# Finding each window's first edge: the sampled search and row gathers replaced by one-hot row selection on the TensorEngine, with matching changes to constants, semaphores, scratch layout and input loading

A Trainium2 kernel in raw Bass, reviewed for correctness before it was run.

## The reference

~~~python
import numpy as np
import jax
import jax.numpy as jnp
def _softmax(x, axis=-1):
    return jax.nn.softmax(x, axis=axis)
def _gelu(x):
    return jax.nn.gelu(x, approximate=True)
def _silu(x):
    return jax.nn.silu(x)
def _sigmoid(x):
    return jax.nn.sigmoid(x)
def _layernorm(x, axis=-1, eps=1e-05):
    m = jnp.mean(x, axis=axis, keepdims=True)
    v = jnp.var(x, axis=axis, keepdims=True)
    return (x - m) / jnp.sqrt(v + eps)
def _scatter_add(tgt, idx, src, axis=0):
    return tgt.at[idx].add(src)
def _segment_sum(src, seg, n):
    return jax.ops.segment_sum(src, seg, n)
kernel_name = 'mk_gnn_resnorm_d1_gnn_r32_53ad30'
def setup_inputs(seed: int=0):
    np.random.seed(seed)
    _w = jnp.asarray
    def _rec_inputs():
        import jax
        import jax.numpy as jnp
        _gk = jax.random.key(seed)
        x = -0.0005121 + 1.001 * jax.random.normal(jax.random.fold_in(_gk, 1), (3125, 64), jnp.float32)
        _s = jax.random.randint(jax.random.fold_in(_gk, 2), (25000,), 0, 3125, jnp.int32)
        _d = jax.random.randint(jax.random.fold_in(_gk, 3), (25000,), 0, 3125, jnp.int32)
        _loop = jnp.arange(3125, dtype=jnp.int32)
        src = jnp.concatenate([_s, _d, _loop])
        dst = jnp.concatenate([_d, _s, _loop])
        _o = jnp.argsort(dst, stable=True)
        src = src[_o]
        dst = dst[_o]
        edge_weight1 = 0.000614103 + 0.999867 * jax.random.normal(jax.random.fold_in(_gk, 12), (53125, 1), jnp.float32)
        return (x, src, dst, edge_weight1)
    x, src, dst, edge_weight1 = _rec_inputs()
    def _L0_gnn_setup():
        import jax, jax.numpy as jnp
        import numpy as np
        N_NODES = 50000
        N_EDGES = 25000
        IN_C, HID_C, OUT_C = (64, 128, 64)
        def _mp_layer(x, src, dst, edge_attr, W, b):
            n = x.shape[0]
            loops = jnp.arange(n, dtype=src.dtype)
            src2 = jnp.concatenate([src, loops])
            dst2 = jnp.concatenate([dst, loops])
            ea2 = jnp.concatenate([edge_attr, jnp.zeros((n, edge_attr.shape[1]), dtype=edge_attr.dtype)], axis=0)
            x_i = x[dst2]
            x_j = x[src2]
            msg = jnp.concatenate([x_i, x_j, ea2], axis=1) @ W + b
            agg = jax.ops.segment_sum(msg, dst2, num_segments=n)
            return jax.nn.relu(agg)
        key = jax.random.key(seed)
        k = jax.random.split(key, 8)
        x = jax.random.normal(k[0], (N_NODES, IN_C), dtype=jnp.float32)
        edge_index = jax.random.randint(k[1], (2, N_EDGES), 0, N_NODES, dtype=jnp.int64)
        edge_attr = jax.random.normal(k[2], (N_EDGES, 1), dtype=jnp.float32)
        s1 = 1.0 / np.sqrt(2 * IN_C + 1)
        s2 = 1.0 / np.sqrt(2 * HID_C + 1)
        W1 = jax.random.uniform(k[3], (2 * IN_C + 1, HID_C), jnp.float32, -s1, s1)
        b1 = jax.random.uniform(k[4], (HID_C,), jnp.float32, -s1, s1)
        W2 = jax.random.uniform(k[5], (2 * HID_C + 1, OUT_C), jnp.float32, -s2, s2)
        b2 = jax.random.uniform(k[6], (OUT_C,), jnp.float32, -s2, s2)
        return {'x': x, 'edge_index': edge_index, 'edge_attr': edge_attr, 'W1': W1, 'b1': b1, 'W2': W2, 'b2': b2}
    _L0_gnn_all = _L0_gnn_setup()
    _L0_gnn_in = {k: v for k, v in _L0_gnn_all.items() if k in ('W1', 'b1', 'W2', 'b2')}
    del _L0_gnn_all
    return {'x': x, 'src': src, 'dst': dst, 'edge_weight1': edge_weight1, 'L0_gnn_W1': _L0_gnn_in['W1'], 'L0_gnn_b1': _L0_gnn_in['b1'], 'L0_gnn_W2': _L0_gnn_in['W2'], 'L0_gnn_b2': _L0_gnn_in['b2']}
def reference(x, src, dst, edge_weight1, L0_gnn_W1, L0_gnn_b1, L0_gnn_W2, L0_gnn_b2):
    import jax
    import jax.numpy as jnp
    def _L0_gnn_ref(x, edge_index, edge_attr, W1, b1, W2, b2):
        import jax, jax.numpy as jnp
        import numpy as np
        N_NODES = 50000
        N_EDGES = 25000
        IN_C, HID_C, OUT_C = (64, 128, 64)
        def _mp_layer(x, src, dst, edge_attr, W, b):
            n = x.shape[0]
            loops = jnp.arange(n, dtype=src.dtype)
            src2 = jnp.concatenate([src, loops])
            dst2 = jnp.concatenate([dst, loops])
            ea2 = jnp.concatenate([edge_attr, jnp.zeros((n, edge_attr.shape[1]), dtype=edge_attr.dtype)], axis=0)
            x_i = x[dst2]
            x_j = x[src2]
            msg = jnp.concatenate([x_i, x_j, ea2], axis=1) @ W + b
            agg = jax.ops.segment_sum(msg, dst2, num_segments=n)
            return jax.nn.relu(agg)
        src, dst = (edge_index[0], edge_index[1])
        h = _mp_layer(x, src, dst, edge_attr, W1, b1)
        h = jax.nn.relu(h)
        out = _mp_layer(h, src, dst, edge_attr, W2, b2)
        return jax.nn.log_softmax(out, axis=1)
    edge_index = jnp.stack([src, dst])
    x = _layernorm(x + _L0_gnn_ref(x, edge_index, edge_weight1, L0_gnn_W1, L0_gnn_b1, L0_gnn_W2, L0_gnn_b2), axis=-1)
    return x
_drawn_inputs = setup_inputs
def setup_inputs(seed=0):
    import zlib
    import numpy as np
    out = dict(_drawn_inputs(seed))
    spreads = {}
    factors = {}
    for name, (base, spread) in spreads.items():
        noise = np.random.default_rng([zlib.crc32(name.encode()), seed]).standard_normal(out[name].shape)
        drawn = base * np.exp(spread * noise) if base else spread * noise
        out[name] = jnp.asarray(drawn.astype(out[name].dtype))
    for name, factor in factors.items():
        out[name] = (out[name] * factor).astype(out[name].dtype)
    return out
~~~

## The kernel before

This version passed the check below.

Parts that the change does not touch are left out, as marked.

~~~python
import concourse.bass as bass
from concourse import mybir
from contextlib import ExitStack
FP32 = mybir.dt.float32
BF16 = mybir.dt.bfloat16
I32 = mybir.dt.int32
ALU = mybir.AluOpType
ACT = mybir.ActivationFunctionType
AX = mybir.AxisListType
N = 3125
C = 64
HID = 128
Q = 125
G = N // Q
EPS = 1e-5
SLOTS = 128
WD = 5
K = N // WD
J = K // Q
PW = 3 * C
XC = C + 1
XW = 3 * XC
SETS = ((0, 8, 0), (9, 8, 10), (17, 8, 18))
SINGLE = 8
KW = 26
KB = 12
ROUND = 12582912.0
BATCHES = ((0, 6), (6, 12), (12, 16), (16, 19), (19, 22), (22, 25))
def gnn(nc, x, dst, edges, edge_attr, W1, b1, W2, b2, out, E):
    EC = E // Q
    BG = max(b - a for a, b in BATCHES)
    with ExitStack() as ctx:
        def sb(name, shape, dt):
            return ctx.enter_context(nc.sbuf_tensor(name, shape, dt))
        def pb(name, shape, dt):
            return ctx.enter_context(nc.psum_tensor(name, shape, dt))
        def sem(name):
            return ctx.enter_context(nc.semaphore(name))
        se_dram = nc.dram_tensor("se_scratch", [N], FP32, kind="Internal").ap()
# ... lines 40 to 42 left out
        w2c = sb("w2c", [HID, 2 * C], FP32)
        ident = sb("ident", [128, 128], FP32)
        ident16 = sb("ident16", [128, Q], BF16)
        iota2 = sb("iota2", [128, SLOTS, 2], BF16)
# ... lines 47 to 56 left out
        def tail(shape, dt):
            n = 1
            for s in shape[1:]:
                n *= s
            n *= 2 if dt in (FP32, I32) else 1
            free[0] -= n + n % 2
            ap = adj[0:shape[0], free[0] - free[0] % 2:free[0] - free[0] % 2 + n]
            free[0] -= free[0] % 2
            if dt is not BF16:
                ap = ap.bitcast(dt)
            if len(shape) == 3:
                ap = ap.rearrange("p (a b) -> p a b", a=shape[1])
            return ap
        se_w = tail([Q, J, WD], FP32)
        se_junk = tail([Q, J * WD, SLOTS], BF16)
        attrs = tail([Q, J, SLOTS], FP32)
        d_f = tail([Q, J, SLOTS], FP32)
        sums_group = free[0] // (G * Q)
        x_rest = tail([Q, G, C], FP32)
        samp = tail([Q, 1], I32)
        ones = tail([Q, EC], BF16)
        brows = tail([KB, HID + C], FP32)
        brest = tail([KB, 2, HID + C], FP32)
        bpart = tail([KB, 3, HID + C], BF16)
        samp_b = tail([Q, Q], FP32)
        junk = tail([Q, J, EC], BF16)
        cnt1 = tail([Q, J], FP32)
        cnt2 = tail([Q, J], FP32)
        row_idx = tail([Q, J], I32)
        off_idx = tail([Q, J], I32)
        rows = tail([Q, J, EC], I32)
        pairs = tail([Q, J, 2 * SLOTS], I32)
        hi_q = tail([Q, J, SLOTS], FP32)
        lo_f = tail([Q, J, SLOTS], FP32)
        hi_f = tail([Q, J, SLOTS], FP32)
        w_f = tail([Q, J, SLOTS], FP32)
        p_f = tail([Q, J, SLOTS], FP32)
        m_f = tail([Q, J, SLOTS], FP32)
        key_f = tail([Q, J, SLOTS], FP32)
        assert free[0] // (G * Q) > 5 and sums_group > 5 * (J - 1) + 2
        keyl = sb("keyl", [128, G, KW], BF16)
        keyr = sb("keyr", [128, G, KW], BF16)
        ohl = [sb(f"ohl{s}", [128, 5 if s == 0 else 4, Q, 2], BF16) for s in range(3)]
        ohr = [sb(f"ohr{s}", [128, 5 if s == 0 else 4, G * WD, 2], BF16) for s in range(3)]
        x3_flat = sb("x3", [Q, G * XW + 1], BF16)
        x3 = x3_flat[:, 0:G * XW].rearrange("p (g c) -> p g c", g=G)
# ... lines 103 to 142 left out
        MW = C + 2
        BANK_GROUPS = 512 // MW
        NBANK = -(-G // BANK_GROUPS)
        gz_dram = nc.dram_tensor("gz_scratch", [N, C], FP32, kind="Internal").ap()
# ... lines 147 to 167 left out
        g_bw2 = tail([2, C], FP32)
        g_vt = tail([2, Q], FP32)
        g_acc = [pset[b // 2][:, b % 2, :] for b in range(NBANK)]
        assert free[0] >= 0
        deg_ready = sem("deg_ready")
        degs_ready = sem("degs_ready")
        flag_ready = sem("flag_ready")
        g_sems = {n: sem("g_" + n) for n in (
            "loaded", "consts", "idx_ready", "attr_ready0", "attr_ready1", "gathered0", "gathered1",
            "oh_ready0", "oh_ready1", "chunk_done0", "chunk_done1", "dst_ready", "acc_done", "sum_ready",
            "u_ready", "t_ready", "ut_ready", "h_ready", "ht_ready", "zp_ready", "zs_ready", "t1_ready",
            "base_ready", "z_stored", "fin", "fin_act", "out_stored")}
        samp_in = sem("samp_in")
        w_in = sem("w_in")
        b_in = sem("b_in")
        xnat_in = sem("xnat_in")
        rows_in = [sem(f"rows_in{j}") for j in range(J)]
        pairs_in = [sem(f"pairs_in{j}") for j in range(J)]
        attrs_in = [sem(f"attrs_in{j}") for j in range(J)]
        se_out = [sem(f"se_out{j}") for j in range(J)]
        se_in = [sem(f"se_in{j}") for j in range(J)]
        o_out = [sem("o_out0"), sem("o_out1")]
        consts = sem("consts")
        sampb_ready = sem("sampb_ready")
        sampm_ready = sem("sampm_ready")
        rowidx_ready = sem("rowidx_ready")
        off_ready = sem("off_ready")
        key_ready = sem("key_ready")
        keyt_done = sem("keyt_done")
        keys_ready = sem("keys_ready")
        xs_rest = sem("xs_rest")
        xs_ready = sem("xs_ready")
        bchain = sem("bias_chain")
        bw_ready = sem("bw_ready")
        sech = sem("se_chain")
        se_parts = sem("se_parts")
        se_ready = sem("se_ready")
        dch = sem("dve_chain")
# ... lines 206 to 217 left out
        zs_ready = sem("zs_ready")
        z3_ready = sem("z3_ready")
        base_ready = sem("base_ready")
        pch = sem("pool_chain")
        acc2_done = sem("acc2_done")
        acc2_read = sem("acc2_read")
        fch = sem("final_chain")
        fact = sem("final_act")
        at = {}
        block = ctx.enter_context(nc.Block())
        @block.gpsimd
        def _(gp):
            gp.memset(ident[:, :], 0.0).then_inc(consts, 1)
            gp.iota(thr[:, :], [[Q * WD, J]], base=0, channel_multiplier=WD,
                    allow_small_or_imprecise_dtypes=True).then_inc(consts, 1)
            gp.wait_ge(consts, 2)
            gp.affine_select(out=ident[:, :], in_=ident[:, :], compare_op=ALU.not_equal, fill=1.0,
                             base=0, pattern=[[-1, 128]], channel_multiplier=1).then_inc(consts, 1)
            gp.memset(ones[:, :], 1.0).then_inc(consts, 1)
            gp.wait_ge(consts, 4)
            gp.tensor_copy(ident16[:, :], ident[:, 0:Q]).then_inc(consts, 1)
            gp.memset(ones_f[:, :], 1.0)
            gp.iota(iota2[:, :, :], [[1, SLOTS], [0, 2]], base=0, channel_multiplier=0,
                    allow_small_or_imprecise_dtypes=True).then_inc(consts, 1)
            gp.memset(keyl[:, :, SINGLE + 1:SINGLE + 2], 0.0).then_inc(consts, 1)
            gp.memset(keyr[:, :, SINGLE + 1:SINGLE + 2], 0.0).then_inc(consts, 1)
            gp.memset(x3[:, :, C:XC], 1.0).then_inc(consts, 1)
            gp.memset(x3[:, :, XC + C:2 * XC], 0.0).then_inc(consts, 1)
            gp.memset(x3[:, :, 2 * XC + C:3 * XC], 0.0).then_inc(consts, 1)
            gp.wait_ge(rowidx_ready, 1)
            def gather_rows(j):
                gp.indirect_dma_start(rows[:, j, :], None, dst,
                                      bass.IndirectOffsetOnAxis(row_idx[:, j:j + 1], 0)).then_inc(rows_in[j], 16)
            def gather_edges(j):
                gp.wait_ge(off_ready, j + 1)
                gp.indirect_dma_start(pairs[:, j, :], None, edges,
                                      bass.IndirectOffsetOnAxis(off_idx[:, j:j + 1], 0)).then_inc(pairs_in[j], 16)
            def gather_attrs(j):
                gp.indirect_dma_start(attrs[:, j, :], None, edge_attr,
                                      bass.IndirectOffsetOnAxis(off_idx[:, j:j + 1], 0)).then_inc(attrs_in[j], 16)
            for j in range(4):
                gather_rows(j)
            gather_edges(0)
            gather_rows(4)
            gather_attrs(0)
            for j in range(1, J):
                gather_edges(j)
            gp.wait_ge(xs_ready, 1)
            gp.tensor_tensor(x_rest, x_nat[:, :, :], x3[:, :, 0:C], ALU.subtract).then_inc(xs_rest, 1)
            for j in range(1, 3):
                gather_attrs(j)
            gp.wait_ge(xs_ready, 2)
            gp.tensor_tensor(x3[:, :, 2 * XC:2 * XC + C], x_rest, x3[:, :, XC:XC + C], ALU.subtract).then_inc(xs_ready, 1)
            for j in range(3, J):
                gather_attrs(j)
            gp.wait_ge(xnat_in, 16)
            def split_sums(j):
                s0, s1, s2 = (stats[:, 5 * j:5 * j + 5, 3 + 3 * k:6 + 3 * k] for k in range(3))
                v = se[:, 5 * j:5 * j + 5]
                r = se_rest[:, 5 * j:5 * j + 5, :]
                wide = [Q, 5, 3]
                gp.wait_ge(se_in[j], 16)
                gp.tensor_copy(s0, v.unsqueeze(2).broadcast_to(wide)).then_inc(sech, 1)
                gp.wait_ge(sech, 4 * j + 1)
                gp.tensor_tensor(r[:, :, 0], v, s0[:, :, 0], ALU.subtract).then_inc(sech, 1)
                gp.wait_ge(sech, 4 * j + 2)
                gp.tensor_copy(s1, r[:, :, 0:1].broadcast_to(wide)).then_inc(sech, 1)
                gp.wait_ge(sech, 4 * j + 3)
                gp.tensor_tensor(r[:, :, 1], r[:, :, 0], s1[:, :, 0], ALU.subtract).then_inc(sech, 1)
                gp.wait_ge(sech, 4 * j + 4)
                gp.tensor_copy(s2, r[:, :, 1:2].broadcast_to(wide)).then_inc(se_parts, 1)
            p0, p1, p2 = (bpart[:, k, :] for k in range(3))
            r0, r1 = brest[:, 0, :], brest[:, 1, :]
# ... lines 291 to 304 left out
            for h in range(G + 1):
                if h < G:
                    gp.wait_ge(acc_read, h + 1)
                    if h >= 1:
                        gp.wait_ge(t_ready, h)
                    gp.tensor_scalar(deg[:, h:h + 1], s_sum[:, C:XC], 1.0, None, ALU.add).then_inc(deg_done, 1)
                    gp.tensor_tensor(u[:, 0:C], s_sum[:, 0:C], x_nat[:, h, :], ALU.add)
                    gp.wait_ge(deg_done, h + 1)
                    gp.tensor_copy(stats[:, h, 0:3], deg[:, h:h + 1].broadcast_to([Q, 3]))
                    gp.tensor_tensor(u[:, C:2 * C], x_nat[:, h, :], deg[:, h:h + 1].broadcast_to([Q, C]), ALU.mult).then_inc(u_ready, 1)
                if h == 0:
                    continue
# ... lines 317 to 320 left out
                gp.tensor_copy(z3[:, d, 0:C], zs[:, 0:C]).then_inc(pch, 1)
                gp.tensor_tensor(t1[:, :], zs[:, C:2 * C], deg[:, d:d + 1].broadcast_to([Q, C]), ALU.mult).then_inc(pch, 1)
                gp.wait_ge(pch, n + 1)
                gp.tensor_tensor(zr[:, :], zs[:, 0:C], z3[:, d, 0:C], ALU.subtract).then_inc(pch, 1)
                gp.wait_ge(pch, n + 2)
                gp.tensor_tensor(t2[:, :], t1[:, :], zs[:, 0:C], ALU.add).then_inc(pch, 1)
                gp.wait_ge(pch, n + 3)
                gp.tensor_copy(z3[:, d, C:2 * C], zr[:, :]).then_inc(pch, 1)
                gp.wait_ge(pch, n + 5)
                gp.tensor_tensor(z3[:, d, 2 * C:3 * C], zr[:, :], z3[:, d, C:2 * C], ALU.subtract).then_inc(z3_ready, 1)
                gp.wait_ge(pch, n + 4)
                gp.tensor_tensor(base[:, d, :], t2[:, :], zs[:, 2 * C:3 * C], ALU.add).then_inc(base_ready, 1)
                n += 5
            gp.wait_ge(flag_ready, 1)
# ... lines 335 to 337 left out
            with gp.If(missed):
                gp.memset(g_free[:, 0:1], 0.0).then_inc(g_sems["base_ready"], 1)
                gp.memset(g_free[:, 1:2], 0.0).then_inc(g_sems["z_stored"], 16)
                gp.memset(g_zero[:, :], 0.0).then_inc(g_sems["consts"], 1)
                gp.memset(g_msg[:, C + 1:C + 2], 1.0).then_inc(g_sems["consts"], 1)
                gp.iota(g_iota[:, :], [[1, N]], base=0, channel_multiplier=0,
                        allow_small_or_imprecise_dtypes=True).then_inc(g_sems["consts"], 1)
                gp.wait_ge(g_sems["loaded"], 16 * 6)
                for layer, table in ((0, x), (1, gz_dram)):
                    if layer:
                        gp.wait_ge(g_sems["z_stored"], 16 * (G + 1))
                    with gp.Fori(0, EC) as c:
                        gp.wait_ge(g_sems[f"chunk_done{layer}"], c + 1)
                        gp.tensor_copy(g_idx[:, :], g_edges[:, bass.ds(c, 1), 0]).then_inc(g_sems["idx_ready"], 1)
                        gp.wait_ge(g_sems["idx_ready"], c + 1 + layer * EC)
                        gp.tensor_copy(g_msg[:, C:C + 1], g_attr[:, bass.ds(c, 1)]).then_inc(g_sems[f"attr_ready{layer}"], 1)
                        gp.indirect_dma_start(g_msg[:, 0:C], None, table,
                                              bass.IndirectOffsetOnAxis(g_idx[:, 0:1], 0)).then_inc(g_sems[f"gathered{layer}"], 16)
                    if layer == 0:
                        with gp.Fori(0, G) as g:
                            gp.wait_ge(g_sems["t1_ready"], g + 1)
                            gp.tensor_tensor(base[:, bass.ds(g, 1), :], t1[:, :].unsqueeze(1), zs[:, 2 * C:3 * C].unsqueeze(1), ALU.add)\
                              .then_inc(g_sems["base_ready"], 1)
        @block.vector
        def _(dve):
            chain = [0]
            def link(ins):
                chain[0] += 1
                ins.then_inc(dch, 1)
                dve.wait_ge(dch, chain[0])
            dve.wait_ge(samp_in, 16)
            dve.tensor_copy(samp_b, samp.broadcast_to([Q, Q])).then_inc(sampb_ready, 1)
            dve.wait_ge(consts, 3)
            dve.tensor_reduce(bmask[:, :], ident[0:KB, 0:KB].rearrange("p (a b) -> p b a", b=3), AX.X, ALU.add)\
               .then_inc(bchain, 1)
            dve.wait_ge(sampm_ready, 1)
            dve.wait_ge(consts, 4)
            for j in range(J):
                ins = dve.scalar_tensor_tensor(out=junk[:, j, 0:Q], in0=acc[0:Q, 0:Q], scalar=thr[:, j:j + 1],
                                               in1=ones[:, 0:Q], op0=ALU.is_lt, op1=ALU.mult,
                                               accum_out=cnt1[:, j:j + 1])
            link(ins)
            dve.tensor_scalar(row_idx, cnt1, -1.0, 0.0, ALU.add, ALU.max).then_inc(rowidx_ready, 1)
            dve.wait_ge(rowidx_ready, 1)
            def offset(j):
                dve.wait_ge(rows_in[j], 16)
                link(dve.scalar_tensor_tensor(out=junk[:, j, :], in0=rows[:, j, :], scalar=thr[:, j:j + 1],
                                              in1=ones[:, :], op0=ALU.is_lt, op1=ALU.mult,
                                              accum_out=cnt2[:, j:j + 1]))
                dve.scalar_tensor_tensor(out=off_idx[:, j:j + 1], in0=row_idx[:, j:j + 1], scalar=float(EC),
                                         in1=cnt2[:, j:j + 1], op0=ALU.mult, op1=ALU.add).then_inc(off_ready, 1)
            for j in range(J - 1):
                offset(j)
            def keys(a, b):
                for j in range(a, b):
                    dve.wait_ge(pairs_in[j], 16)
                    ins = dve.tensor_scalar(d_f[:, j, :], pairs[:, j, 1::2], thr[:, j:j + 1], None, ALU.subtract)
                srcs = pairs[:, a:b, 0::2]
                dve.tensor_scalar(hi_q[:, a:b, :], srcs, 1.0 / Q, 0.5 / Q - 0.5, ALU.mult, ALU.add)
                link(ins)
                link(dve.scalar_tensor_tensor(out=w_f[:, a:b, :], in0=d_f[:, a:b, :], scalar=-float(WD - 1),
                                              in1=d_f[:, a:b, :], op0=ALU.add, op1=ALU.mult))
                link(dve.tensor_scalar(hi_f[:, a:b, :], hi_q[:, a:b, :], ROUND, ROUND, ALU.add, ALU.subtract))
                dve.tensor_scalar(p_f[:, a:b, :], w_f[:, a:b, :], 0.0, 8192.0, ALU.is_gt, ALU.mult)
                link(dve.scalar_tensor_tensor(out=m_f[:, a:b, :], in0=hi_f[:, a:b, :], scalar=float(WD),
                                              in1=d_f[:, a:b, :], op0=ALU.mult, op1=ALU.add))
                dve.scalar_tensor_tensor(out=lo_f[:, a:b, :], in0=hi_f[:, a:b, :], scalar=-float(Q), in1=srcs,
                                         op0=ALU.mult, op1=ALU.add)
                dve.tensor_tensor(key_f[:, a:b, :], m_f[:, a:b, :], p_f[:, a:b, :], ALU.add).then_inc(key_ready, 1)
            def attr_sums(j, r0, r1):
                dve.wait_ge(attrs_in[j], 16)
                for r in range(r0, r1):
                    dve.scalar_tensor_tensor(out=se_junk[:, j * WD + r, :], in0=d_f[:, j, :], scalar=float(r),
                                             in1=attrs[:, j, :], op0=ALU.is_equal, op1=ALU.mult,
                                             accum_out=se_w[:, j, r:r + 1]).then_inc(se_ready, 1)
            def onehots(g, s):
                w0, n, k0 = SETS[s]
                n = n // 2 + (s == 0)
                if g >= 1:
                    dve.wait_ge(built[s], g)
                    if s == 0:
                        dve.wait_ge(built[3], g)
                for oh, key in ((ohl, keyl), (ohr, keyr)):
                    ins = dve.tensor_tensor(
                        out=oh[s][:, :, :, :],
                        in0=iota2[:, 0:Q, :].unsqueeze(1).broadcast_to([128, n, Q, 2]),
                        in1=key[:, g, k0:k0 + 2 * n].rearrange("p (q o k) -> p q o k", o=1, k=2)
                        .broadcast_to([128, n, Q, 2]),
                        op=ALU.is_equal)
                ins.then_inc(oh_ready[s], 1)
            keys(0, 1)
            offset(J - 1)
            dve.wait_ge(consts, 11)
            dve.wait_ge(keys_ready, 1)
            for s in range(3):
                onehots(0, s)
            for s in range(3):
                onehots(1, s)
            attr_sums(0, 0, WD)
            keys(1, J)
            for s in range(2):
                onehots(2, s)
            for h in range(G):
                dve.wait_ge(acc_done, h + 1)
                if h >= 1:
                    dve.wait_ge(u_ready, h)
                dve.tensor_reduce(s_sum[:, :], acc[0:Q, 0:XW].rearrange("p (t c) -> p c t", t=3), AX.X, ALU.add)\
                   .then_inc(acc_read, 1)
                if h + 2 < G:
                    onehots(h + 2, 2)
                if h == 0:
# ... lines 449 to 453 left out
                    dve.scalar_tensor_tensor(out=bw[:, :], in0=bpart[:, 2, :], scalar=bmask[:, 2:3], in1=r1,
                                             op0=ALU.mult, op1=ALU.add).then_inc(bw_ready, 1)
                if h + 3 == 5:
                    dve.wait_ge(keys_ready, 3)
# ... lines 458 to 523 left out
            with dve.If(missed):
                chain = [0]
                def link(ins):
                    chain[0] += 1
                    ins.then_inc(g_sems["fin"], 1)
                    dve.wait_ge(g_sems["fin"], chain[0])
                dve.wait_ge(g_sems["consts"], 3)
                dve.wait_ge(g_sems["loaded"], 16 * 6)
                for layer in range(2):
                    with dve.Fori(0, EC) as c:
                        dve.wait_ge(g_sems[f"chunk_done{layer}"], c + 1)
                        dve.tensor_copy(g_dst[:, :], g_edges[:, bass.ds(c, 1), 1]).then_inc(g_sems["dst_ready"], 1)
                        dve.wait_ge(g_sems["dst_ready"], c + 1 + layer * EC)
                        dve.tensor_scalar(g_onehot[:, :], g_iota[:, :], g_dst[:, 0:1], None, ALU.is_equal)\
                           .then_inc(g_sems[f"oh_ready{layer}"], 1)
# ... lines 539 to 545 left out
                    if layer == 0:
                        with dve.Fori(0, G) as g:
# ... lines 548 to 557 left out
                            dve.scalar_tensor_tensor(out=t1[:, :], in0=dense[0:Q, C:2 * C], scalar=g_v[:, 0:1],
                                                     in1=zs[:, 0:C], op0=ALU.mult, op1=ALU.add).then_inc(g_sems["t1_ready"], 1)
                dve.wait_ge(g_sems["base_ready"], G + 1)
                bc = lambda t: t[:, :].unsqueeze(2).broadcast_to([Q, G, C])
                link(dve.tensor_tensor(go[:, :, :], g_sum[:, :, 0:C], base[:, :, :], ALU.add))
                link(dve.tensor_scalar(go[:, :, :], go[:, :, :], 0.0, None, ALU.max))
                link(dve.tensor_reduce(gm[:, :], go[:, :, :], AX.X, ALU.max))
                link(dve.tensor_tensor(go[:, :, :], go[:, :, :], bc(gm), ALU.subtract))
                dve.wait_ge(g_sems["fin_act"], 1)
                link(dve.tensor_reduce(gs[:, :], ge[:, :, :], AX.X, ALU.add))
                dve.wait_ge(g_sems["fin_act"], 2)
                link(dve.tensor_tensor(go[:, :, :], go[:, :, :], bc(gw), ALU.subtract))
                link(dve.tensor_tensor(go[:, :, :], go[:, :, :], x_nat[:, :, :], ALU.add))
                link(dve.tensor_reduce(gm[:, :], go[:, :, :], AX.X, ALU.add))
                link(dve.tensor_scalar(gm[:, :], gm[:, :], 1.0 / C, None, ALU.mult))
                link(dve.tensor_tensor(go[:, :, :], go[:, :, :], bc(gm), ALU.subtract))
                dve.wait_ge(g_sems["fin_act"], 3)
                link(dve.tensor_reduce(gs[:, :], ge[:, :, :], AX.X, ALU.add))
                dve.wait_ge(g_sems["fin_act"], 4)
                link(dve.reciprocal(gm[:, :], gw[:, :]))
                link(dve.tensor_tensor(ge[:, :, :], go[:, :, :], bc(gm), ALU.mult))
        @block.scalar
        def _(act):
            act.preload_act_table_set("natural_log_exp_and_others")
            act.wait_ge(xnat_in, 16)
            act.activation(x3[:, :, 0:C], x_nat[:, :, :], ACT.Copy).then_inc(xs_ready, 1)
            def copy_keys(key, bank, g0, n):
                src = bank.rearrange("p (g k) -> p g k", g=n)
                act.activation(key[:, g0:g0 + n, 0:9], src[:, :, 0:9], ACT.Copy)
                return act.activation(key[:, g0:g0 + n, 10:26], src[:, :, 9:25], ACT.Copy)
            act.wait_ge(keyt_done, 1)
            copy_keys(keyl, acc[:, 0:Q], 0, 5)
            copy_keys(keyr, acc[:, Q:2 * Q], 0, 5).then_inc(keys_ready, 1)
            act.wait_ge(xs_rest, 1)
            act.activation(x3[:, :, XC:XC + C], x_rest, ACT.Copy).then_inc(xs_ready, 1)
            def evacuate(g, s):
                if g == sums_group and s == 0:
# ... lines 595 to 597 left out
                if s == 3:
                    w0 = SINGLE * WD
                    act.activation(adj4[0:Q, g, :, w0:w0 + WD],
                                   dense[0:Q, 0:G * WD].rearrange("p (h e) -> p h e", h=G), ACT.Copy)\
# ... lines 602 to 658 left out
                    act.wait_ge(g_sems["z_stored"], 16 * (g + 1))
                    act.activation(zs[:, :], dense[0:Q, 0:3 * C], ACT.Copy).then_inc(g_sems["zs_ready"], 1)
                act.wait_ge(g_sems["fin"], 4)
                act.activation(ge[:, :, :], go[:, :, :], ACT.Exp).then_inc(g_sems["fin_act"], 1)
                act.wait_ge(g_sems["fin"], 5)
                act.activation(gw[:, :], gs[:, :], ACT.Ln).then_inc(g_sems["fin_act"], 1)
                act.wait_ge(g_sems["fin"], 10)
                act.activation(ge[:, :, :], go[:, :, :], ACT.Square).then_inc(g_sems["fin_act"], 1)
                act.wait_ge(g_sems["fin"], 11)
                act.activation(gw[:, :], gs[:, :], ACT.Sqrt, scale=1.0 / C, bias=EPS).then_inc(g_sems["fin_act"], 1)
        @block.tensor
        def _(pe):
            pe.wait_ge(consts, 3)
            pe.wait_ge(sampb_ready, 1)
            pe.matmul(acc[0:Q, 0:Q], samp_b, ident[0:Q, 0:Q], start=True, stop=True).then_inc(sampm_ready, 1)
            pe.wait_ge(rowidx_ready, 1)
            pe.wait_ge(key_ready, 1)
            pe.transpose(acc[:, 0:Q], lo_f[:, 0, :], ident[0:Q, 0:Q])
            pe.transpose(acc[:, Q:2 * Q], key_f[:, 0, :], ident[0:Q, 0:Q]).then_inc(keyt_done, 1)
            def build(g, s):
                if g >= 1:
                    pe.wait_ge(evac[s], g)
                pe.wait_ge(oh_ready[s], g + 1)
                for i in range(8):
                    ins = pe.matmul(
                        pset[s][0:Q, i // 4, 0:4 * WD * G].rearrange("p (h e) -> p h e", h=G)[:, :, i % 4 * WD:(i % 4 + 1) * WD],
                        ohl[s][:, i // 2, :, i % 2], ohr[s][:, i // 2, :, i % 2], start=True, stop=True)
                ins.then_inc(built[s], 1)
            def build_single(g):
# ... lines 688 to 713 left out
            for g in range(-1, G + 1):
# ... lines 715 to 753 left out
                if d:
# ... lines 755 to 758 left out
                    pe.matmul(dense[:, 256:256 + Q], w1c[:, :], ut[:, :], start=True, stop=False)
                    pe.matmul(dense[:, 256:256 + Q], bw[:, 0:HID], vt[:, :], start=False, stop=True).then_inc(h_ready, 1)
                if l:
                    layer1(g, 17, G)
# ... lines 763 to 773 left out
                if d:
                    pe.wait_ge(ht_ready, h + 1)
                    pe.matmul(dense[0:Q, 0:2 * C], ht[:, :], w2c[:, :], start=True, stop=True)
                    pe.matmul(dense[0:Q, 2 * C:3 * C], vt[:, :], bw[:, HID:HID + C], start=True, stop=True).then_inc(zp_ready, 1)
            layer2(1, 8, G - 2)
            layer2(2, 0, G - 2)
# ... lines 780 to 782 left out
            for g in range(3, G):
# ... lines 784 to 786 left out
                if g == BATCHES[0][1]:
                    pe.wait_ge(deg_ready, 1)
                    pe.wait_ge(zs_ready, G)
                    pe.matmul(dense[0:1, 0:1], deg_sum[:, :], ones_f[:, :], start=True, stop=True).then_inc(degs_ready, 1)
            pe.wait_ge(flag_ready, 1)
            pe.wait_ge(o_out[0], 16 * ((len(BATCHES) + 1) // 2))
            pe.wait_ge(o_out[1], 16 * (len(BATCHES) // 2))
            missed = pe.value_load(flag[0:1, 0:1], min_val=0, max_val=1)
            with pe.If(missed):
                pe.wait_ge(g_sems["consts"], 3)
                pe.wait_ge(g_sems["loaded"], 16 * 6)
                for layer in range(2):
# ... lines 799 to 812 left out
                    for b in range(NBANK):
                        ins = pe.matmul(g_acc[b][:, :], g_zero[:, 0:128], g_zero[:, :], start=False, stop=True)
                    ins.then_inc(g_sems["acc_done"], 1)
                    if layer == 0:
                        with pe.Fori(0, G) as g:
                            pe.wait_ge(g_sems["u_ready"], 2 * g + 2)
                            pe.transpose(dense[:, 0:Q], u[:, :], ident[0:Q, 0:Q])
                            pe.transpose(dense[0:2, Q:2 * Q], g_v[:, :], ident[0:Q, 0:Q]).then_inc(g_sems["t_ready"], 1)
                            pe.wait_ge(g_sems["ut_ready"], g + 1)
                            pe.matmul(dense[:, 256:256 + Q], w1c[:, :], ut[:, :], start=True, stop=False)
                            pe.matmul(dense[:, 256:256 + Q], g_bw1, g_vt, start=False, stop=True).then_inc(g_sems["h_ready"], 1)
                            pe.wait_ge(g_sems["ht_ready"], g + 1)
                            pe.matmul(dense[0:Q, 0:2 * C], ht[:, :], w2c[:, :], start=True, stop=True)
                            pe.matmul(dense[0:Q, 2 * C:3 * C], g_vt, g_bw2, start=True, stop=True).then_inc(g_sems["zp_ready"], 1)
        @block.sync
        def _(sp):
            with nc.allow_non_contiguous_dma(reason="one target per partition"):
                sp.dma_start(samp, dst[:, 0:1]).then_inc(samp_in, 16)
            sp.dma_start(x_nat[:, :, :], x.rearrange("(g q) c -> q g c", q=Q)).then_inc(xnat_in, 16)
            sp.dma_start(w1c[0:C, :], W1[C:2 * C, :]).then_inc(w_in, 16)
            sp.dma_start(w1c[C:2 * C, :], W1[0:C, :]).then_inc(w_in, 16)
            sp.dma_start(w2c[:, 0:C], W2[HID:2 * HID, :]).then_inc(w_in, 16)
            sp.dma_start(w2c[:, C:2 * C], W2[0:HID, :]).then_inc(w_in, 16)
            for col, n, b, w in ((0, HID, b1, W1[2 * C:2 * C + 1, :]), (HID, C, b2, W2[2 * HID:2 * HID + 1, :])):
                sp.dma_start(brows[0:3, col:col + n], b.rearrange("(a n) -> a n", a=1).broadcast_to([3, n])).then_inc(b_in, 16)
                sp.dma_start(brows[3:KB, col:col + n], w.broadcast_to([KB - 3, n])).then_inc(b_in, 16)
            with nc.allow_non_contiguous_dma(reason="one number per node"):
                for j in range(J):
                    sp.wait_ge(se_ready, (j + 1) * WD)
                    sp.dma_start(se_dram[j * Q * WD:(j + 1) * Q * WD].rearrange("(p r) -> p r", r=WD), se_w[:, j, :])\
                      .then_inc(se_out[j], 16)
                    sp.wait_ge(se_out[j], 16)
                    sp.dma_start(se[:, 5 * j:5 * j + 5],
                                 se_dram[j * Q * WD:(j + 1) * Q * WD].rearrange("(g q) -> q g", q=Q))\
                      .then_inc(se_in[j], 16)
            for i, (a, b) in enumerate(BATCHES):
                sp.wait_ge(fch, at["stored", i])
                sp.dma_start(out[a * Q:b * Q, :].rearrange("(g q) c -> q g c", q=Q),
                             f_v[i % 2][:, 0:b - a, :]).then_inc(o_out[i % 2], 16)
            sp.wait_ge(flag_ready, 1)
            sp.wait_ge(o_out[0], 16 * ((len(BATCHES) + 1) // 2))
            sp.wait_ge(o_out[1], 16 * (len(BATCHES) // 2))
            missed = sp.value_load(flag[0:1, 0:1], min_val=0, max_val=1)
            with sp.If(missed):
                sp.dma_start(g_edges[:, :, :], edges[0:E, :].rearrange("(p j) t -> p j t", p=Q)).then_inc(g_sems["loaded"], 16)
                sp.dma_start(g_attr[:, :], edge_attr[0:E, 0].rearrange("(p j) -> p j", p=Q)).then_inc(g_sems["loaded"], 16)
                for t, b, w in ((g_bw1, b1, W1[2 * C:2 * C + 1, :]), (g_bw2, b2, W2[2 * HID:2 * HID + 1, :])):
                    sp.dma_start(t[0:1, :], b.rearrange("(a n) -> a n", a=1)).then_inc(g_sems["loaded"], 16)
                    sp.dma_start(t[1:2, :], w).then_inc(g_sems["loaded"], 16)
                with sp.Fori(0, G) as g:
                    sp.wait_ge(g_sems["zs_ready"], g + 1)
                    sp.dma_start(gz_dram[bass.ds(g * Q, Q), :], zs[:, 0:C]).then_inc(g_sems["z_stored"], 16)
                sp.wait_ge(g_sems["fin"], 13)
                sp.dma_start(out.rearrange("(g q) c -> q g c", q=Q), ge[:, :, :]).then_inc(g_sems["out_stored"], 16)
                sp.wait_ge(g_sems["out_stored"], 16)
def kernel(x, src, dst, edge_weight1, L0_gnn_W1, L0_gnn_b1, L0_gnn_W2, L0_gnn_b2):
    import numpy as _np
    import concourse.bacc as _bacc
    from concourse import mybir as _mybir
    from concourse.bass_utils import run_bass_kernel_spmd as _run
    nc = _bacc.Bacc("TRN2", target_bir_lowering=False, num_devices=1)
    E = src.shape[0]
    arrays, args = {}, []
    edges = _np.stack([_np.asarray(src), _np.asarray(dst)], axis=1)
    edges = _np.concatenate([edges, _np.full((128, 2), N, edges.dtype)], axis=0)
    dst_rows = _np.asarray(dst).reshape(Q, -1)
    attr = _np.concatenate([_np.asarray(edge_weight1)[:, 0], _np.zeros(128, _np.float32)])[:, None]
    for name, a in (("x", x), ("dst", dst_rows), ("edges", edges), ("edge_attr", attr), ("W1", L0_gnn_W1), ("b1", L0_gnn_b1),
                    ("W2", L0_gnn_W2), ("b2", L0_gnn_b2)):
        a = _np.ascontiguousarray(a)
        arrays[f"in_{name}"] = a
        args.append(nc.dram_tensor(f"in_{name}", a.shape, _mybir.dt.from_np(a.dtype), kind="ExternalInput").ap())
    out = nc.dram_tensor("out_0", [N, C], _mybir.dt.float32, kind="ExternalOutput").ap()
    gnn(nc, *args, out, E)
    r = _run(nc, [arrays], core_ids=[0])
    return r.results[0]["out_0"]
~~~

## The change

The kernel must find, for each of 625 five-node windows, the first edge in the sorted target list. The new version loads the whole list as 125 rows of 425, each preceded by its own first target and the next row's. It builds a one-hot row selector per block of windows and lets an fp32 matmul deliver both the selected row and its base edge number to PSUM. This removes five indirect row gathers and a round trip from the start of the kernel. The load of `x` is split so that its larger part is issued after the first edge gather.

~~~diff
--- before.py
+++ after.py
@@ -22,8 +22,9 @@
 XW = 3 * XC
 SETS = ((0, 8, 0), (9, 8, 10), (17, 8, 18))
 SINGLE = 8
 KW = 26
+XA = 8
 KB = 12
 ROUND = 12582912.0
 BATCHES = ((0, 6), (6, 12), (12, 16), (16, 19), (19, 22), (22, 25))
 def gnn(nc, x, dst, edges, edge_attr, W1, b1, W2, b2, out, E):
@@ -72,20 +73,22 @@
         attrs = tail([Q, J, SLOTS], FP32)
         d_f = tail([Q, J, SLOTS], FP32)
         sums_group = free[0] // (G * Q)
         x_rest = tail([Q, G, C], FP32)
-        samp = tail([Q, 1], I32)
+        dst_rows = tail([Q, EC + 2], I32)
+        rows_f = tail([Q, EC + 1], FP32)
+        edge_of = tail([Q, J, 2], FP32)
+        block_of = tail([Q, J], FP32)
+        iota5 = tail([Q, Q], FP32)
+        past = tail([Q, J, Q], FP32)
+        pick = tail([Q, J, Q], FP32)
         ones = tail([Q, EC], BF16)
         brows = tail([KB, HID + C], FP32)
         brest = tail([KB, 2, HID + C], FP32)
         bpart = tail([KB, 3, HID + C], BF16)
-        samp_b = tail([Q, Q], FP32)
         junk = tail([Q, J, EC], BF16)
-        cnt1 = tail([Q, J], FP32)
         cnt2 = tail([Q, J], FP32)
-        row_idx = tail([Q, J], I32)
         off_idx = tail([Q, J], I32)
-        rows = tail([Q, J, EC], I32)
         pairs = tail([Q, J, 2 * SLOTS], I32)
         hi_q = tail([Q, J, SLOTS], FP32)
         lo_f = tail([Q, J, SLOTS], FP32)
         hi_f = tail([Q, J, SLOTS], FP32)
@@ -176,22 +179,23 @@
             "loaded", "consts", "idx_ready", "attr_ready0", "attr_ready1", "gathered0", "gathered1",
             "oh_ready0", "oh_ready1", "chunk_done0", "chunk_done1", "dst_ready", "acc_done", "sum_ready",
             "u_ready", "t_ready", "ut_ready", "h_ready", "ht_ready", "zp_ready", "zs_ready", "t1_ready",
             "base_ready", "z_stored", "fin", "fin_act", "out_stored")}
-        samp_in = sem("samp_in")
+        dst_in = sem("dst_in")
         w_in = sem("w_in")
         b_in = sem("b_in")
         xnat_in = sem("xnat_in")
-        rows_in = [sem(f"rows_in{j}") for j in range(J)]
         pairs_in = [sem(f"pairs_in{j}") for j in range(J)]
         attrs_in = [sem(f"attrs_in{j}") for j in range(J)]
         se_out = [sem(f"se_out{j}") for j in range(J)]
         se_in = [sem(f"se_in{j}") for j in range(J)]
         o_out = [sem("o_out0"), sem("o_out1")]
         consts = sem("consts")
-        sampb_ready = sem("sampb_ready")
-        sampm_ready = sem("sampm_ready")
-        rowidx_ready = sem("rowidx_ready")
+        pick_consts = sem("pick_consts")
+        rowsf_ready = sem("rowsf_ready")
+        pick_ready = sem("pick_ready")
+        rows_done = sem("rows_done")
+        pickch = sem("pick_chain")
         off_ready = sem("off_ready")
         key_ready = sem("key_ready")
         keyt_done = sem("keyt_done")
         keys_ready = sem("keys_ready")
@@ -226,16 +230,22 @@
         at = {}
         block = ctx.enter_context(nc.Block())
         @block.gpsimd
         def _(gp):
+            gp.iota(iota5, [[WD, Q]], base=0, channel_multiplier=0,
+                    allow_small_or_imprecise_dtypes=True).then_inc(pick_consts, 1)
+            gp.iota(block_of, [[Q * WD, J]], base=0, channel_multiplier=0,
+                    allow_small_or_imprecise_dtypes=True).then_inc(pick_consts, 1)
+            gp.iota(rows_f[:, EC:EC + 1], [[0, 1]], base=0, channel_multiplier=EC,
+                    allow_small_or_imprecise_dtypes=True).then_inc(pick_consts, 1)
+            gp.iota(thr[:, :], [[Q * WD, J]], base=0, channel_multiplier=WD,
+                    allow_small_or_imprecise_dtypes=True).then_inc(pick_consts, 1)
+            gp.memset(ones[:, :], 1.0).then_inc(pick_consts, 1)
             gp.memset(ident[:, :], 0.0).then_inc(consts, 1)
-            gp.iota(thr[:, :], [[Q * WD, J]], base=0, channel_multiplier=WD,
-                    allow_small_or_imprecise_dtypes=True).then_inc(consts, 1)
-            gp.wait_ge(consts, 2)
+            gp.wait_ge(consts, 1)
             gp.affine_select(out=ident[:, :], in_=ident[:, :], compare_op=ALU.not_equal, fill=1.0,
                              base=0, pattern=[[-1, 128]], channel_multiplier=1).then_inc(consts, 1)
-            gp.memset(ones[:, :], 1.0).then_inc(consts, 1)
-            gp.wait_ge(consts, 4)
+            gp.wait_ge(consts, 2)
             gp.tensor_copy(ident16[:, :], ident[:, 0:Q]).then_inc(consts, 1)
             gp.memset(ones_f[:, :], 1.0)
             gp.iota(iota2[:, :, :], [[1, SLOTS], [0, 2]], base=0, channel_multiplier=0,
                     allow_small_or_imprecise_dtypes=True).then_inc(consts, 1)
@@ -243,23 +253,16 @@
             gp.memset(keyr[:, :, SINGLE + 1:SINGLE + 2], 0.0).then_inc(consts, 1)
             gp.memset(x3[:, :, C:XC], 1.0).then_inc(consts, 1)
             gp.memset(x3[:, :, XC + C:2 * XC], 0.0).then_inc(consts, 1)
             gp.memset(x3[:, :, 2 * XC + C:3 * XC], 0.0).then_inc(consts, 1)
-            gp.wait_ge(rowidx_ready, 1)
-            def gather_rows(j):
-                gp.indirect_dma_start(rows[:, j, :], None, dst,
-                                      bass.IndirectOffsetOnAxis(row_idx[:, j:j + 1], 0)).then_inc(rows_in[j], 16)
             def gather_edges(j):
                 gp.wait_ge(off_ready, j + 1)
                 gp.indirect_dma_start(pairs[:, j, :], None, edges,
                                       bass.IndirectOffsetOnAxis(off_idx[:, j:j + 1], 0)).then_inc(pairs_in[j], 16)
             def gather_attrs(j):
                 gp.indirect_dma_start(attrs[:, j, :], None, edge_attr,
                                       bass.IndirectOffsetOnAxis(off_idx[:, j:j + 1], 0)).then_inc(attrs_in[j], 16)
-            for j in range(4):
-                gather_rows(j)
             gather_edges(0)
-            gather_rows(4)
             gather_attrs(0)
             for j in range(1, J):
                 gather_edges(j)
             gp.wait_ge(xs_ready, 1)
@@ -269,9 +272,9 @@
             gp.wait_ge(xs_ready, 2)
             gp.tensor_tensor(x3[:, :, 2 * XC:2 * XC + C], x_rest, x3[:, :, XC:XC + C], ALU.subtract).then_inc(xs_ready, 1)
             for j in range(3, J):
                 gather_attrs(j)
-            gp.wait_ge(xnat_in, 16)
+            gp.wait_ge(xnat_in, 32)
             def split_sums(j):
                 s0, s1, s2 = (stats[:, 5 * j:5 * j + 5, 3 + 3 * k:6 + 3 * k] for k in range(3))
                 v = se[:, 5 * j:5 * j + 5]
                 r = se_rest[:, 5 * j:5 * j + 5, :]
@@ -364,30 +367,38 @@
             def link(ins):
                 chain[0] += 1
                 ins.then_inc(dch, 1)
                 dve.wait_ge(dch, chain[0])
-            dve.wait_ge(samp_in, 16)
-            dve.tensor_copy(samp_b, samp.broadcast_to([Q, Q])).then_inc(sampb_ready, 1)
-            dve.wait_ge(consts, 3)
+            dve.wait_ge(dst_in, 16)
+            dve.tensor_copy(rows_f[:, 0:EC], dst_rows[:, 2:EC + 2]).then_inc(rowsf_ready, 1)
+            dve.wait_ge(pick_consts, 3)
+            dve.tensor_tensor(edge_of, dst_rows[:, 0:2].unsqueeze(1).broadcast_to([Q, J, 2]),
+                              block_of.unsqueeze(2).broadcast_to([Q, J, 2]), ALU.subtract).then_inc(pickch, 1)
+            dve.wait_ge(pickch, 1)
+            def pick_row(j):
+                dve.tensor_scalar(past[:, j, :], iota5, edge_of[:, j, 1:2], None, ALU.is_gt).then_inc(pickch, 1)
+                dve.wait_ge(pickch, j + 2)
+                dve.scalar_tensor_tensor(out=pick[:, j, :], in0=iota5, scalar=edge_of[:, j, 0:1],
+                                         in1=past[:, j, :], op0=ALU.is_gt, op1=ALU.subtract).then_inc(pick_ready, 1)
+            def row_bank(j):
+                return pset[j // 2][0:Q, j % 2, :]
+            def offset(j):
+                dve.wait_ge(rows_done, j + 1)
+                link(dve.scalar_tensor_tensor(out=junk[:, j, :], in0=row_bank(j)[:, 0:EC], scalar=thr[:, j:j + 1],
+                                              in1=ones[:, :], op0=ALU.is_lt, op1=ALU.mult,
+                                              accum_out=cnt2[:, j:j + 1]))
+                dve.scalar_tensor_tensor(out=off_idx[:, j:j + 1], in0=row_bank(j)[:, EC:EC + 1], scalar=1.0,
+                                         in1=cnt2[:, j:j + 1], op0=ALU.mult, op1=ALU.add).then_inc(off_ready, 1)
+            pick_row(0)
+            pick_row(1)
+            dve.wait_ge(pick_consts, 5)
+            offset(0)
+            for j in range(2, J):
+                pick_row(j)
+            dve.wait_ge(consts, 2)
             dve.tensor_reduce(bmask[:, :], ident[0:KB, 0:KB].rearrange("p (a b) -> p b a", b=3), AX.X, ALU.add)\
                .then_inc(bchain, 1)
-            dve.wait_ge(sampm_ready, 1)
-            dve.wait_ge(consts, 4)
-            for j in range(J):
-                ins = dve.scalar_tensor_tensor(out=junk[:, j, 0:Q], in0=acc[0:Q, 0:Q], scalar=thr[:, j:j + 1],
-                                               in1=ones[:, 0:Q], op0=ALU.is_lt, op1=ALU.mult,
-                                               accum_out=cnt1[:, j:j + 1])
-            link(ins)
-            dve.tensor_scalar(row_idx, cnt1, -1.0, 0.0, ALU.add, ALU.max).then_inc(rowidx_ready, 1)
-            dve.wait_ge(rowidx_ready, 1)
-            def offset(j):
-                dve.wait_ge(rows_in[j], 16)
-                link(dve.scalar_tensor_tensor(out=junk[:, j, :], in0=rows[:, j, :], scalar=thr[:, j:j + 1],
-                                              in1=ones[:, :], op0=ALU.is_lt, op1=ALU.mult,
-                                              accum_out=cnt2[:, j:j + 1]))
-                dve.scalar_tensor_tensor(out=off_idx[:, j:j + 1], in0=row_idx[:, j:j + 1], scalar=float(EC),
-                                         in1=cnt2[:, j:j + 1], op0=ALU.mult, op1=ALU.add).then_inc(off_ready, 1)
-            for j in range(J - 1):
+            for j in range(1, J):
                 offset(j)
             def keys(a, b):
                 for j in range(a, b):
                     dve.wait_ge(pairs_in[j], 16)
@@ -425,10 +436,9 @@
                         .broadcast_to([128, n, Q, 2]),
                         op=ALU.is_equal)
                 ins.then_inc(oh_ready[s], 1)
             keys(0, 1)
-            offset(J - 1)
-            dve.wait_ge(consts, 11)
+            dve.wait_ge(consts, 9)
             dve.wait_ge(keys_ready, 1)
             for s in range(3):
                 onehots(0, s)
             for s in range(3):
@@ -578,9 +588,9 @@
                 link(dve.tensor_tensor(ge[:, :, :], go[:, :, :], bc(gm), ALU.mult))
         @block.scalar
         def _(act):
             act.preload_act_table_set("natural_log_exp_and_others")
-            act.wait_ge(xnat_in, 16)
+            act.wait_ge(xnat_in, 32)
             act.activation(x3[:, :, 0:C], x_nat[:, :, :], ACT.Copy).then_inc(xs_ready, 1)
             def copy_keys(key, bank, g0, n):
                 src = bank.rearrange("p (g k) -> p g k", g=n)
                 act.activation(key[:, g0:g0 + n, 0:9], src[:, :, 0:9], ACT.Copy)
@@ -667,12 +677,15 @@
                 act.wait_ge(g_sems["fin"], 11)
                 act.activation(gw[:, :], gs[:, :], ACT.Sqrt, scale=1.0 / C, bias=EPS).then_inc(g_sems["fin_act"], 1)
         @block.tensor
         def _(pe):
-            pe.wait_ge(consts, 3)
-            pe.wait_ge(sampb_ready, 1)
-            pe.matmul(acc[0:Q, 0:Q], samp_b, ident[0:Q, 0:Q], start=True, stop=True).then_inc(sampm_ready, 1)
-            pe.wait_ge(rowidx_ready, 1)
+            pe.wait_ge(rowsf_ready, 1)
+            pe.wait_ge(pick_consts, 3)
+            for j in range(J):
+                pe.wait_ge(pick_ready, j + 1)
+                pe.matmul(pset[j // 2][0:Q, j % 2, 0:EC + 1], pick[:, j, :], rows_f, start=True, stop=True)\
+                  .then_inc(rows_done, 1)
+            pe.wait_ge(consts, 2)
             pe.wait_ge(key_ready, 1)
             pe.transpose(acc[:, 0:Q], lo_f[:, 0, :], ident[0:Q, 0:Q])
             pe.transpose(acc[:, Q:2 * Q], key_f[:, 0, :], ident[0:Q, 0:Q]).then_inc(keyt_done, 1)
             def build(g, s):
@@ -825,11 +838,13 @@
                             pe.matmul(dense[0:Q, 0:2 * C], ht[:, :], w2c[:, :], start=True, stop=True)
                             pe.matmul(dense[0:Q, 2 * C:3 * C], g_vt, g_bw2, start=True, stop=True).then_inc(g_sems["zp_ready"], 1)
         @block.sync
         def _(sp):
-            with nc.allow_non_contiguous_dma(reason="one target per partition"):
-                sp.dma_start(samp, dst[:, 0:1]).then_inc(samp_in, 16)
-            sp.dma_start(x_nat[:, :, :], x.rearrange("(g q) c -> q g c", q=Q)).then_inc(xnat_in, 16)
+            sp.dma_start(dst_rows, dst).then_inc(dst_in, 16)
+            xg = x.rearrange("(g q) c -> q g c", q=Q)
+            sp.dma_start(x_nat[:, 0:XA, :], xg[:, 0:XA, :]).then_inc(xnat_in, 16)
+            sp.wait_ge(pairs_in[0], 16)
+            sp.dma_start(x_nat[:, XA:G, :], xg[:, XA:G, :]).then_inc(xnat_in, 16)
             sp.dma_start(w1c[0:C, :], W1[C:2 * C, :]).then_inc(w_in, 16)
             sp.dma_start(w1c[C:2 * C, :], W1[0:C, :]).then_inc(w_in, 16)
             sp.dma_start(w2c[:, 0:C], W2[HID:2 * HID, :]).then_inc(w_in, 16)
             sp.dma_start(w2c[:, C:2 * C], W2[0:HID, :]).then_inc(w_in, 16)
@@ -874,9 +889,11 @@
     E = src.shape[0]
     arrays, args = {}, []
     edges = _np.stack([_np.asarray(src), _np.asarray(dst)], axis=1)
     edges = _np.concatenate([edges, _np.full((128, 2), N, edges.dtype)], axis=0)
-    dst_rows = _np.asarray(dst).reshape(Q, -1)
+    first = _np.asarray(dst)[::E // Q][1:]
+    dst_rows = _np.concatenate([_np.concatenate([[-1], first])[:, None], _np.concatenate([first, [N]])[:, None],
+                                _np.asarray(dst).reshape(Q, -1)], axis=1).astype(_np.int32)
     attr = _np.concatenate([_np.asarray(edge_weight1)[:, 0], _np.zeros(128, _np.float32)])[:, None]
     for name, a in (("x", x), ("dst", dst_rows), ("edges", edges), ("edge_attr", attr), ("W1", L0_gnn_W1), ("b1", L0_gnn_b1),
                     ("W2", L0_gnn_W2), ("b2", L0_gnn_b2)):
         a = _np.ascontiguousarray(a)
~~~

## The check

The check is the build for the chip, then a run in the instruction-level simulator with its race detector on. The run must end, and the outputs must be finite and agree with the reference within bounds. The ways it can end:

A. it passes
B. a data race: two accesses to the same memory (SBUF, PSUM or DRAM) that nothing orders, a PSUM bank conflict among them
C. a semaphore race: a wait that different increments can meet, or an increment or clear that is not ordered with a wait and can change what the wait sees
D. deadlock or hang: instructions wait on each other for ever, whether the build finds the cycle, the simulator stops, or the run times out
E. NaN or inf turns up in an output or on the way
F. wrong values: finite, but they differ from the reference by more than the check allows
G. a read of memory that was never written or still holds another tile's data, or an access out of bounds
H. the build refuses the kernel: no space, an operand or instruction that the hardware rules do not allow, or a check of the builder such as low-precision accumulation
I. the chip stops the program with an error

## The review, before the run

**Selection logic.** `pick` is (5p > first[r] − 625j) − (5p > first[r+1] − 625j). That is 1 exactly when first[r] < thr ≤ first[r+1]. The sentinels −1 and N=3125 cover thr=0 and thr=3120, and sorted targets make the row unique. If all 425 entries lie below thr, the offset is (r+1)·425, which is correct. On the host, `first` has 124 entries, so both added columns have 125, and the array is cast to int32.

**Numerics.** One selector entry is 1 and the rest are 0. Values reach 3124 in the rows and 124·425 = 52700 in column `EC`, all exact in fp32. The earlier version already relied on fp32 matmuls of target values.

**PSUM.** Block j uses `pset[j // 2][0:Q, j % 2, :]`, five different banks, with 426 ≤ 512 columns.
- DVE reads bank j after `rows_done >= j+1`, while PE writes other banks.
- The banks are next written by `build(0, s)`, behind `oh_ready[s]`. DVE raises that after every `offset`.
- `offset(J - 1)` now precedes `keys(0, 1)`, so any PE write after `key_ready` is also ordered.
- Each DVE op takes one PSUM tensor input.

**Semaphore counts.**
- `pick_consts`: `iota5`, `block_of` and the `rows_f` column make 3; `thr` and `ones` make 5. DVE waits for 3 and later 5; PE waits for 3.
- `consts`: memset 1, affine_select 2, `ident16` 3, `iota2` 4, two key memsets 6, three `x3` memsets 9. The waits are 1, 2 and 9.
- `pickch`: `edge_of` makes 1, and `pick_row(j)` raises it to j+2 and waits for j+2, called in order 0 to 4.
- `xnat_in`: two loads of 16. Both visible readers wait for 32, which partial increments cannot meet.

**Deadlock.** `offset(0)` needs only matmul 0, which needs `pick_ready` 1. PE's matmul 2 waits for `pick_row(2)`, which follows `offset(0)`. SP's `wait_ge(pairs_in[0], 16)` depends on Pool constants, the target load, DVE and PE, none of which needs the second part of `x` or the weights. ACT waits for all of `x`, but nothing before `pairs_in[0]` waits on ACT.

**Same-engine dependencies.** `edge_of`, `past` and `cnt2` are each followed by a wait before use. `rows_f` is written by DVE in columns 0–424 and by Pool in column 425, disjoint bytes, and PE waits for both. No column is left unwritten.

**Scratch in `adj`.** Taking the tail to start at G·G·Q = 78125, `sums_group` stays 23. The key buffers move by only 36 elements, ending at 48808 instead of 48772, so both assertions hold. Some of the things that moved to earlier groups or are new:
- `bpart` now starts at 62474 (end of group 19). DVE consumes it at h = 0, long before group 19 is evacuated.
- `dst_rows`, `rows_f`, `pick` and `ones` are dead before the first `onehots`.
- `off_idx` moved from group 20 to 60328, in group 19. The late `gather_attrs(4)` still reads it by DMA.

**Least trust.** ACT's write of group 19 must follow completion of that DMA. The completion is observed in `attr_sums(4, ...)`, whose place in the h loop is not shown. The assertion `sums_group > 5 * (J - 1) + 2` fits one row per trip, with j=4 at h = 15 to 19 and look-ahead h+3. The first wait on `attrs_in[4]` then falls at h = 15, when only group 18's one-hots have been issued. Group 19 follows, so the order holds with about one trip of margin. A stale `consts` or `xnat_in` wait in omitted lines is the other unknown, but the constants reach PE through `oh_ready`, so no such wait looks needed.

**Legality.** Mixed int32/fp32 DVE inputs, iota into fp32, `[P,1]` scalars sliced from 3-D views and PSUM input with `accum_out` all have close precedents in the earlier version. Six semaphores replace nine.

Chances: A 88%, B 4%, C 1%, D 2%, E 0.5%, F 1.5%, G 1%, H 1.5%, I 0.5%.

Forecast: A

## The result

The version passed the check. It also gave the right result on a Trainium2 chip.

## Why

**Row selection.** The host puts each row's first target and the next row's first target in front of the row, with −1 and N at the ends. `edge_of` subtracts 625j from both. `pick` is then (5p > first[r] − 625j) − (5p > first[r+1] − 625j).

That is 1 only for the row with first[r] < thr ≤ first[r+1]. For thr = 0 the sentinel −1 selects row 0. For thr = 3120 the sentinel N closes the last row. If all 425 entries lie below thr, the sum is (r+1)·425, the start of the next row. An end sentinel below 3120 would leave the last window (thr = 3120) with no row, and its offset would come out as zero plus a count over zeros.

**The operand is whole.** The matmul sums over all 125 rows, so an unwritten value in `rows_f` would be read even where `pick` is zero. DVE writes columns 0 to 424 (`rowsf_ready`), and Pool writes column 425, which is the third increment of `pick_consts`. PE waits for both with `pe.wait_ge(rowsf_ready, 1)` and `pe.wait_ge(pick_consts, 3)`. A wait of 2 on both PE and DVE would have left column 425 unordered; a wait of 2 on PE alone would still be covered, because `pick_ready` follows DVE's own wait for 3.

**PSUM.** Block j uses `pset[j // 2][0:Q, j % 2, :]`, five different regions of 426 columns. DVE reads block j behind `dve.wait_ge(rows_done, j + 1)`, and PE does not write block j again in this loop.

The next visible writers are the `build` matmuls, behind `pe.wait_ge(oh_ready[s], g + 1)`. DVE raises that semaphore after all five `offset` calls. One shared region for all five blocks would have let PE overwrite a row before DVE had counted it.

**Order without a cycle.** DVE issues `pick_row(0)` and `pick_row(1)`, then `offset(0)`. That waits for matmul 0, which needs `pick_ready` 1 and no later increment of it. PE then stands at matmul 2 until DVE, past `offset(0)`, issues `pick_row(2)`.

SP waits at `sp.wait_ge(pairs_in[0], 16)` before the rest of `x` and the weights. Pool issues `gather_edges(0)` before its `gp.wait_ge(xs_ready, 1)`. DVE and PE need neither `x` nor a weight for that gather. Had Pool waited for `xs_ready` first, SP, Pool and ACT would have waited in a ring.

**Counts.** `consts` now reaches 9: memset, affine_select, `ident16`, `iota2`, two key memsets and three `x3` memsets. `pick_consts` reaches 5. `thr` and `ones` are increments 4 and 5, and DVE waits for 5 before `offset(0)`.

The two loads of `x` give `xnat_in` 32. Both visible waits rose to 32, and Pool's first read of `x_nat` comes after ACT's copy through `xs_ready`. A wait left at 16 would have let ACT copy groups 8 to 24 before they were loaded.

**Scratch.** If the tail starts at G·G·Q = 78125, `off_idx` moves from 64542 to 60328, from group 20 to group 19, and `bpart` now begins at 62474. The last `gather_attrs` still use `off_idx` late. The evacuation into group 19 therefore has to come after them.

Visible code gives one route: `attr_sums` waits on `attrs_in[j]` on DVE, and the one-hots that lead to group 19 are also DVE work. The trip that issues `attr_sums(4, ...)` is in lines left out. The check ran with its race detector on and reported nothing.

**Not settled.** The start of the tail and the margin at group 19 are inferred. The branch under `missed` recomputes the output from `edges`, and nothing shown says whether a run took it, so a right output alone does not prove that the selection was right. No variant with a wait removed was run, so each slip named above is not run.

## On a chip

The run on a Trainium2 chip gave the right result, which does not by itself show that the fp32 selection matmul delivered exact targets and base edge numbers up to 52700: the branch under `missed` recomputes the output from `edges`, and whether it ran is not shown. No skill page states that such a matmul is exact. A simulator pass alone leaves open the real timing: the Trainium skill's page on PSUM says two engines in one bank and quadrant at once raise an error and can corrupt data, and one run shows one timing. Here the five separate regions (banks, as the printed uses of `pset` suggest; its declaration is left out) and the `rows_done` waits keep PE and DVE apart during the selection.

## The review in hindsight

The forecast was right. The deciding steps were the ones done with numbers: the two-comparison proof that `pick` selects one row, including both sentinels; the recount of `consts` to 9 and `pick_consts` to 5; and the observation that "nothing before `pairs_in[0]` waits on ACT", which rules out the ring that the postponed load could have closed.

The review also recomputed the scratch offsets and found that `off_idx` had moved into group 19, which no changed line says directly. It marked this as the place of least trust and fitted a schedule to `sums_group > 5 * (J - 1) + 2`. The h = 15 figure was an inference about omitted lines, worded as conditional. The pass agrees with it and does not prove it.

One small gap: it counted readers that wait on `xnat_in` and did not mention Pool's `x_rest` subtraction, which reads `x_nat` with no such wait. It is safe because `gp.wait_ge(xs_ready, 1)` follows ACT's wait for 32.

## What to carry to other kernels

When a gather is replaced by a one-hot matmul, prove that exactly one row is selected at both ends of the range, and that every element of the moving operand is written, unselected rows included. When constants move between semaphores or a load is split, recount every wait, and find the readers that are covered only through another engine's wait. When buffers are carved one after another from reused memory, recompute the addresses of the buffers whose declarations did not change, because those carved after a changed one can move too. When a load is postponed behind a result, list everything which that result needs and check that the load is not among it.
